# A change to a kernel

A Trainium2 kernel in raw Bass. Each change is traced through the code before it is run; then its result is given, and at the end why.

## The inputs

From the reference program:

~~~python
kernel_name = 'mk_macaron_d2_jaxref_r8_3be298'
~~~

The reference program's inputs, by name, type and shape:

~~~text
L0_attn_x: float32 [1, 1024, 256]
L0_attn_Wq: float32 [256, 256]
L0_attn_bq: float32 [256]
L0_attn_Wk: float32 [256, 256]
L0_attn_bk: float32 [256]
L0_attn_Wv: float32 [256, 256]
L0_attn_bv: float32 [256]
L0_attn_Wo: float32 [256, 256]
L0_attn_bo: float32 [256]
L0_ffn_w1: float32 [1024, 256]
L0_ffn_b1: float32 [1024]
L0_ffn_w2: float32 [256, 1024]
L0_ffn_b2: float32 [256]
L1_attn_in_proj_weight: float32 [1024, 256]
L1_attn_conv1d_weight: float32 [512, 4]
L1_attn_x_proj_weight: float32 [160, 512]
L1_attn_dt_proj_weight: float32 [512, 128]
L1_attn_dt_proj_bias: float32 [512]
L1_attn_A_log: float32 [512, 16]
L1_attn_D: float32 [512]
L1_attn_out_proj_weight: float32 [256, 512]
L1_ffn_centroids: float32 [16, 256]
L1_ffn_gate_bias: float32 [16]
L1_ffn_wg_s: float32 [256, 256]
L1_ffn_wu_s: float32 [256, 256]
L1_ffn_wd_s: float32 [256, 256]
L1_ffn_wg: float32 [16, 256, 128]
L1_ffn_wu: float32 [16, 256, 128]
L1_ffn_wd: float32 [16, 128, 256]
~~~

## The kernel

This version passes the check below. Parts that the changes do not touch are left out, as marked.

~~~python
from contextlib import ExitStack
import numpy as np
import concourse.bass as bass
from concourse import mybir
F = mybir.dt.float32
R = mybir.dt.float32r
BF = mybir.dt.bfloat16
U32 = mybir.dt.uint32
ALU = mybir.AluOpType
ACT = mybir.ActivationFunctionType
AX = mybir.AxisListType.X
P = 128
S = 1024
D = 256
NT = S // P
CH = 512
NCH = S // CH
TC = CH // P
FF = 1024
NH = 16
DI = 512
DN = 16
NE = 16
EPS = 1e-5
NB = (2 * S + NE * (P - 1)) // P
WB = 4
RW = D + 4
NROW = 1 + 2 * S + NB * P
CONST = {}
# ... lines 30 to 34 left out
NCONST = _at
class Sig:
    def __init__(self, sem, keys, step=1):
        self.sem, self.step = sem, step
        self.no = {k: i + 1 for i, k in enumerate(keys)}
        self.n = 0
        assert len(self.no) == len(keys)
    def at(self, *k):
        return self.sem, self.step * self.no[k]
    def inc(self, *k):
        self.n += 1
        assert self.no[k] == self.n, (k, self.no[k], self.n)
        return self.sem, self.step
class Own:
    def __init__(self, sem):
        self.sem, self.n = sem, 0
    def inc(self):
        self.n += 1
        return self.sem, 1
    def at(self):
        return self.sem, self.n
class Area:
    def __init__(self, t, n):
        self.t, self.n, self.at = t, n, 0
    def take(self, n):
        a = self.at
        self.at += n
        assert self.at <= self.n, (self.at, self.n)
        return self.t[:, a:a + n]
def norm_steps(s, ch):
    yield [("stat", s, ch, 0)]
    yield [("stat", s, ch, 1)]
    yield [("rstd", s, ch)]
    yield [("nrm", s, ch, 0)]
    yield [("nrm", s, ch, 1)]
    if (s, ch) == (5, 0):
        for k in range(2):
            yield [("tr1", s, ch, k), ("xn", s, ch, k)]
        return
    yield [("tr", s, ch)]
    yield [("xn", s, ch, 0)]
    yield [("xn", s, ch, 1)]
# ... lines 77 to 81 left out
    for ch in range(NCH):
        after = norm_steps(s, 1) if ch == 0 else norm_steps(s + 1, 0)
# ... lines 84 to 92 left out
def values_steps(ch):
    for n in range(2):
        yield [("vj", ch, n), ("vadd", ch, n)]
def off_groups(ch, i):
    w = (ch * TC + i) * P
    units = []
    for c0, n in ((0, min(w, CH)), (CH, w - CH)):
        if n > 0:
            hpb = 2 if n <= 256 else 1
            units += [(h0, c0, n, hpb) for h0 in range(0, 4, 2 * hpb)]
    return units
def maxima_steps(ch, g):
    for i in range(TC):
        if i % 2 == 0:
            yield [("diag", ch, g, i)]
        for j in range(len(off_groups(ch, i))):
            yield [("off", ch, g, i, j)]
    yield [("mx", ch, g)]
    yield [("mtt", ch, g)]
LAG = 2
# ... lines 113 to 129 left out
def takes(seg):
    x, *a = seg[0]
    if x == "sc":
        return len(seg) * (0.1 + 0.00075 * (CH - max(0, (a[2] - a[0] * TC) * P)))
    if x == "off":
        _, _, n, hpb = off_groups(a[0], a[2])[a[3]]
        return 0.2 + 0.001 * 2 * hpb * n
    return {"diag": 1.3, "mx": 0.8}.get(x, 0.0)
def by_time(streams, needs):
    streams, stand = [list(s) for s in streams], set()
    while any(streams):
        ready = [s for s in streams if s and all(n in stand for x in s[0][1] for n in needs.get(x, []))]
        _, seg = min(ready, key=lambda s: s[0][0]).pop(0)
        stand.update(seg)
        yield seg
def spread(segs, a, b):
    total, t, out = sum(takes(s) for s in segs), 0.0, []
    for s in segs:
        out.append((a + (b - a) * t / total, s))
        t += takes(s)
    return out
# ... lines 151 to 167 left out
    def turned(w, u, at):
        return [(at, [("pj", 1, w, u), ("rp1", 1, w, u)]), (at + 3, [("rp2", 1, w, u)])]
    maxima, heads, ends, t = [], [], {}, 0.0
    for ch, g in groups:
# ... lines 172 to 176 left out
    done, over = 0.0, {}
    for k, (ch, g) in enumerate(groups):
        segs = list(heads_steps(ch, g))
        a = max(ends[ch, g] + 4, done)
        done = a + 1.1 * sum(takes(s) for s in segs)
# ... lines 182 to 186 left out
    heads.sort(key=lambda s: s[0])
# ... lines 188 to 205 left out
PAIRS = [(b, min(NB, b + 2)) for b in range(0, NB, 2)]
GROUPS = [(a, min(NB, a + WB)) for a in range(0, NB, WB)]
MW = [("in", 0, 1536), ("in", 1536, 2048), ("xp", 0, 768), ("dt", 0, 512), ("outw", 0, 1024)]
# ... lines 209 to 252 left out
def use(step, out, parts=1):
    return [[step + ((v,) if parts > 1 else ())] for v in range(parts)] + [[out]]
def dt_side(ch):
    side = [[[("xc2", ch, m)]] for m in range(4)]
    side += [use(("xdt", ch), ("dts", ch), 3), use(("xbc", ch), ("bct", ch), 3), use(("trb", ch), ("btx", ch))]
    for m in range(4):
        side += [use(("dt", ch, m), ("dta", ch, m)), [[("dte", ch, m)]]]
    side += [[[("dtl", ch)] + [("du", ch, m) for m in range(4)]]]
    return side + [use(("tru", ch, i), ("dut", ch, i)) for i in range(TC)]
def leave_side():
    side = [use(("mo", 0, i), ("mox", 0, i), 3) for i in range(TC)]
    for seg in norm_steps(5, 0):
        side.append([[x] for x in seg] if seg[0][0] == "tr1" else [seg])
    return side
def enter_alone():
    def conv(ch, h, *taps):
        return [("conv", ch, h, w) for w in taps]
    def proj(ch, *tiles):
        return [("in", ch, m) for m in tiles]
    stat0, stat1, rstd, nrm0, nrm1, tr, xn0, xn1 = norm_steps(4, 1)
    yield proj(0, 0) + stat0 + stat1 + rstd + proj(0, 1) + conv(0, 0, 0) + proj(0, 2, 3) + conv(0, 0, 1, 2, 3)
    yield proj(0, 4) + [("silu", 0, 0)] + proj(0, 5) + nrm0 + nrm1 + tr + conv(0, 1, 0, 1) + xn0 + xn1
    yield proj(0, 6, 7) + conv(0, 1, 2, 3)
    yield [("xc2", 0, 0), ("xc2", 0, 1), ("silu", 0, 1)] + proj(1, 0, 1, 2, 3) + [("xc2", 0, 2), ("xc2", 0, 3)]
    yield [("xdt", 0, v) for v in range(3)] + conv(1, 0, 0) + [("xbc", 0, v) for v in range(3)] + [("dts", 0)] + conv(1, 0, 1)
    yield [("dt", 0, 0), ("dt", 0, 1)] + proj(1, 4) + [("bct", 0), ("dta", 0, 0), ("trb", 0), ("dt", 0, 2)] + proj(1, 5) + conv(1, 0, 2)
    yield [("dta", 0, 1), ("dt", 0, 3)] + proj(1, 6) + conv(1, 0, 3) + [("dta", 0, 2)] + proj(1, 7) + conv(1, 1, 0)
    yield [("dta", 0, 3), ("btx", 0)] + conv(1, 1, 1) + [("dte", 0, m) for m in range(4)] + conv(1, 1, 2, 3) + [("dtl", 0)]
    yield [("spB", 0, 1), ("stB", 0, 1), ("spC", 0, 0), ("stC", 0, 0), ("dg", 0, 0), ("silu", 1, 0), ("silu", 1, 1)]
    for m in range(4):
        yield [("du", 0, m), ("tru", 0, m), ("dut", 0, m)]
UNITS = [(2 * p + j, m) for p in range(DN // 2) for m in range(4) for j in range(2)]
GIVE, SUM, KEEP = 1, 3, 3
def state_steps(sides):
    sides = [list(s) for s in sides]
    units = [(ch, n, m) for ch in range(NCH) for n, m in UNITS]
    pairs = [(ch, n) for ch in range(NCH) for n in range(0, DN, 2)]
    held = []
    out = [("bringC", 0, 1)]
    n_units = len(units)
    for k in range(n_units + SUM + 4):
        u = k % 8
        side = sides[0] or (sides[1] if k >= len(UNITS) + 8 else [])
        if k < n_units:
            ch, n, m = units[k]
            out += [("ea", ch, n, m), ("bm" if n % 2 else "pb", ch, n, m), ("scan", ch, n, m)]
            if k // 8 + 1 < len(pairs):
                c2, up = pairs[k // 8 + 1]
                out += {0: [("spB", c2, up + 1)], 1: [("stB", c2, up + 1)], 4: [("dg", c2, up)],
                        5: [("spC", c2, up)], 6: [("stC", c2, up)]}.get(u, [])
        if 0 <= k - GIVE < n_units:
            out.append(("cm", *units[k - GIVE]))
        if 0 <= k - KEEP < len(UNITS):
            out.append(("keep", *units[k - KEEP]))
        if k > 8 and u == 1 and k < n_units:
            out.append(("bringC", *units[k][:2]))
        if 0 <= k - SUM < n_units:
            out.append(("ya", *units[k - SUM]))
        for late, x in ((SUM + 1, "gate"), (SUM + 2, "ghi"), (SUM + 3, "glo")):
            if 0 <= k - late < n_units and units[k - late][1] == DN - 1:
                out.append((x, units[k - late][0], units[k - late][2]))
        if held:
            out += held.pop(0)
        elif side and (len(side[0]) == 1 or u == 1 or (len(side[0]) == 2 and u in (2, 3, 6))):
            held = list(side.pop(0))
            out += held.pop(0)
        yield out
        out = []
    for last in held:
        yield last
    assert not any(sides)
def mamba_steps():
    yield from enter_alone()
    yield from state_steps((dt_side(1), leave_side()))
    yield [("wld",), ("mol",)]
def steps():
    stat0, stat1, rstd, nrm0, nrm1, tr, xn0, xn1 = (seg[0] for seg in norm_steps(0, 0))
    out = [("load",), ("abs", 0), stat0, stat1, ("sum", 0), rstd, ("cut", 0), ("abs", 1), nrm0, nrm1, tr, ("quant", 0), xn0, xn1,
           ("sum", 1), ("cut", 1), ("quant", 1), ("const",)]
    for part in (ffn_steps(0), attention_steps(), [[("late",)]], ffn_steps(1), moe_steps(0), mamba_steps(), moe_steps(1)):
        for seg in part:
            out += seg
    return out + [("out",)]
def build(nc, d):
    plan = steps()
# ... lines 338 to 340 left out
    def of(name, *more):
        return [k + (m,) for k in args[name] for m in more] if more else args[name]
    ctx = ExitStack()
    with ctx:
        def sb(name, shape, dt):
            return ctx.enter_context(nc.sbuf_tensor(name, shape, dt))
        def sig(name, keys, step=1):
            return Sig(ctx.enter_context(nc.semaphore(name)), keys, step)
        def own(name):
            return Own(ctx.enter_context(nc.semaphore(name)))
        pe, act, dve, pool, sp = nc.tensor, nc.scalar, nc.vector, nc.gpsimd, nc.sync
        PS = ctx.enter_context(nc.psum_tensor("PS", [P, 8, 512], F))
        X = sb("X", [P, NT, D], F)
        C = sb("C", [P, NCONST], F)
# ... lines 355 to 357 left out
        with nc.sbuf_tensor("XN", [P, 2, 2, NCH, CH], R) as XN:
            pass
        XNF = sb("XNF", [P, 2, 2, NCH, CH], F)
        HOT = sb("HOT", [P, 32], R)
        NEG = sb("NEG", [P, 128], R)
        TRI = sb("TRI", [P, 2 * P], BF)
        SM = sb("SM", [P, 320], F)
        CN = sb("CN", [P, 64], R)
        early = ExitStack()
        NRA, NFA = 22528, 17792
        RA = early.enter_context(nc.sbuf_tensor("RA", [P, NRA], R))
        FA = early.enter_context(nc.sbuf_tensor("FA", [P, NFA], F))
        GX = [nc.dram_tensor(f"GX{u}", [NB * P, RW], F, kind="Internal").ap() for u in range(2)]
        GY = nc.dram_tensor("GY", [NROW, D], F, kind="Internal").ap()
        def cst(name):
            a, n = CONST[name]
            return C[:, a:a + n]
        ident = cst("ident")
# ... lines 376 to 380 left out
        def bank(i):
            return PS[:, i, :]
        def xn(k, ch, a=0, b=CH):
            return XN[:, 0, k, ch, a:b], XN[:, 1, k, ch, a:b]
        def three(a, b):
            return [(a[0], b[0]), (a[1], b[0]), (a[0], b[1])]
        def group(out, pairs, start=True, stop=True, skip=False):
            for i, (a, b) in enumerate(pairs):
                last = pe.matmul(out, a, b, start=start and i == 0, stop=stop and i == len(pairs) - 1, skip_group_check=skip)
            return last
        def turn_over(out, in_):
            return pe.matmul(out, in_, ident, start=True, stop=True, is_transpose=True)
# ... lines 393 to 444 left out
        def pair(*use):
            k = pair_no[use]
            return PS[:, 2 * (k % 2):2 * (k % 2) + 2, :]
# ... lines 448 to 470 left out
        sad = sig("s_sadd", of("sadd"))
# ... lines 472 to 481 left out
        e4e = [sig(f"s_e4_out{i}", [k for k in of("e4") if k[1] % 2 == i]) for i in range(2)]
        bck = [sig(f"s_back{i}", [(u, b) for u in range(2) for b in range(NB) if b // 2 % 2 == i], 16) for i in range(2)]
        yld = ldr + [sig(f"s_yload{h}", [k for k in of("yload") if k[1] == h], 16) for h in range(2, NT // 2)]
        cmb = sig("s_comb", of("comb"))
        mwl = [sig(f"s_ld_mw{i}", [(k,) for k in range(len(MW)) if k % 2 == i], 16) for i in range(2)]
        mws = sig("s_mw", of("mws"))
        ind, ine = sig("s_in", of("in")), sig("s_in_out", of("in"))
        pre = sig("s_conv_pad", [(ch,) for ch in range(NCH)])
        cvd = sig("s_conv", [(ch, 2 * h + v) for ch, h in of("silu") for v in range(2)])
        sld = sig("s_silu", [(ch, 2 * h + v) for ch, h in of("silu") for v in range(2)])
        xcd = sig("s_xc2", of("xc2"))
        xdd, xbd2 = (sig(n_, [x[1:2] for x in plan if x[0] == w and x[2] == 2]) for n_, w in (("s_xdt", "xdt"), ("s_xbc", "xbc")))
        dth, dtl = sig("s_dt_hi", of("dts")), sig("s_dt_lo", of("dts"))
        bch, bcl = sig("s_bc_hi", of("bct")), sig("s_bc_lo", of("bct"))
        dtm = sig("s_dt", of("dt"))
        dab, drl = sig("s_dt_abs", of("dta")), sig("s_dt_relu", [(m,) for m in range(4)])
        dln = sig("s_dt_ln", of("dtl", 0, 1, 2, 3))
        dud = sig("s_du", of("du"))
        spb, stb = sig("s_bspread", of("spB")), sig("s_bstore", of("stB"))
        trb, btc, btd = sig("s_b_tr", of("trb")), sig("s_b_copy", of("btx")), sig("s_b_turned", of("btx"))
        tru, dut = sig("s_du_tr", of("tru")), sig("s_du_turned", of("dut"))
        dgd = sig("s_diag", of("dg"))
        spc, stc = sig("s_cspread_even", of("spC")), sig("s_cstore", of("stC"))
        brc = sig("s_cspread_odd", of("bringC"))
        ead, scd = sig("s_ea", of("ea")), sig("s_scan", of("scan"))
        pbd, bmd = sig("s_b_pe", of("pb")), sig("s_b_pool", of("bm"))
        cma, cmb_ = [sig(f"s_cm{j}", [k for k in of("cm") if k[1] % 2 == j]) for j in range(2)]
        kpd = sig("s_keep", of("keep"))
        yad = sig("s_ya", of("ya"))
        def cmd(ch, n, m):
            return (cmb_ if n % 2 else cma).at(ch, n, m)
# ... lines 513 to 515 left out
        mol, mlx = sig("s_mol", [(i,) for i in range(TC)]), sig("s_mol_x", [(i,) for i in range(TC)])
# ... lines 517 to 524 left out
        for ch in range(NCH):
# ... lines 526 to 535 left out
        V = FA[:, 0:4096].rearrange("p (t n) -> p t n", t=8)
        rope = [FA[:, 4096 + i * S:4096 + i * S + S] for i in range(2)]
        ra, fa = Area(RA[:, 6144:], NRA - 6144), Area(FA[:, 6144:], NFA - 3072 - 6144)
        KT = ra.take(8 * S).rearrange("p (j n) -> p j n", j=8)
        QT = ra.take(8 * CH).rearrange("p (j n) -> p j n", j=8)
        stage = [[ra.take(CH) for _ in range(2)] for _ in range(2)]
        MT = [ra.take(CH) for _ in range(2)]
        Mhl = ra.take(TC * 8).rearrange("p (t n) -> p t n", t=TC)
        Mh, Ml = (Mhl.rearrange("p t (r s j) -> p t r s j", r=2, s=2)[:, :, :, s_, :] for s_ in range(2))
        PT = [fa.take(CH) for _ in range(12)]
# ... lines 546 to 552 left out
        for ch in range(NCH):
# ... lines 554 to 558 left out
        WE = sb("WE", [P, NE * 768], F)
        with nc.sbuf_tensor("RB", [P, NRA2], R) as RB:
            pass
        RBF = sb("RBF", [P, NRA2], F)
        FB = sb("FB", [P, NFA2], F)
# ... lines 564 to 576 left out
        WS = [[ra.take(768) for _ in range(2)] for _ in range(2)]
        HS = [[ra.take(CH) for _ in range(2)] for _ in range(3)]
# ... lines 579 to 594 left out
        def t8(n):
            return small.take(NT * n).rearrange("p (t e) -> p t e", t=NT)
# ... lines 597 to 605 left out
        for ch in range(NCH):
            tmp[4, ch], st[4, ch] = [b[:, 0:D] for b in bufs], st4[ch]
        ra, fa = Area(RB, 8704), Area(FB, NFA2 - 3072)
        MWO = {}
# ... lines 610 to 614 left out
        DT = [ra.take(CH) for _ in range(2)]
        BCt = ra.take(CH)
        wa = Area(WE, NE * 768)
        xrs = [a_.take(4 * 516).rearrange("p (m n) -> p m n", m=4) for a_ in (wa, fa)]
        xc, sz, dl, uu = zip(*[[a_.take(4 * CH).rearrange("p (m n) -> p m n", m=4) for _ in range(4)] for a_ in (wa, fa)])
# ... lines 620 to 626 left out
        diag = [inw.take(TC * P) for _ in range(3)]
# ... lines 628 to 631 left out
        BT = [inw.take(TC * 16).rearrange("p (t n) -> p t n", t=TC) for _ in range(NCH)]
        DUT0 = xrs[0].rearrange("p m n -> p (m n)")[:, 0:TC * CH].rearrange("p (t n) -> p t n", t=TC)
        DUT = [[xrs[0].rearrange("p m n -> p (m n)")[:, i * CH:i * CH + CH] for i in range(TC)],
# ... lines 635 to 641 left out
        cw = cst("cw")
# ... lines 643 to 753 left out
        def tensor_program():
# ... lines 755 to 771 left out
            def claim_ring(use):
                if ring_prev[use]:
                    name, *key = ring_prev[use]
                    if name == "sc":
                        pe.wait_ge(*exd.at(*key))
                    elif name == "fin":
                        pe.wait_ge(*fnd.at(*key))
                    else:
                        pe.wait_ge(*oxd.at(*key))
                return bank(ring_bank[use])
            regs = {}
            for x, *a in plan:
                if x == "sum":
                    i, = a
                    if i == 0:
                        pe.wait_ge(*pset.at("ones"))
                    pe.wait_ge(*asum.at(i))
                    pe.matmul(bank(i)[:, 0:1], ones1, SM[:, i * 4:i * 4 + 1], start=True, stop=True).then_inc(*qsum.inc(i))
                elif x == "tr":
                    s, ch = a
# ... lines 792 to 804 left out
                        pe.wait_ge(*xno.at(s, 0, 1))
                    elif (s, ch) in ((1, 0), (3, 0)):
                        pe.wait_ge(*xno.at(s - 1, 1, 1))
                    for i in range(TC):
                        if i % 2 == 0:
                            pe.wait_ge(*nrm.at(s, ch, i // 2))
                        for k in range(2):
# ... lines 812 to 822 left out
                elif x == "up":
                    u, ch, f = a
                    if f == 0:
                        pe.wait_ge(*xno.at(2 * u, ch, 1))
                        if u == ch == 0:
                            pe.wait_ge(*wq.at(0))
                    if f > 1:
# ... lines 830 to 883 left out
                    def score(out, ii, hh, c0, c1, start, stop):
                        r = slice(64 * (hh % 2), 64 * (hh % 2) + 64)
                        return pe.matmul(out, QT[r, 2 * g + hh // 2, ii * P:ii * P + P], KT[r, 2 * g + hh // 2, c0:c1], start=start, stop=stop, skip_group_check=True)
# ... lines 887 to 937 left out
                elif x == "oproj":
                    ch, i = a
                    bk = claim_ring((x, ch, i))
                    AT = [XN[:, s_, :, ch, :] for s_ in range(2)]
                    A = [[v[:, k, i * P:i * P + P] for v in AT] for k in range(2)]
                    if i == 0:
                        pe.wait_ge(*atl.at(ch))
                    group(bk[:, 0:D], [q for k in range(2) for q in three(A[k], [w[:, k, :] for w in Wo])]).then_inc(*opd.inc(ch, i))
                elif x == "route":
                    u, ch = a
                    s = 3 + 2 * u
                    if ch == 0 and u == 0:
                        pe.wait_ge(*cen.at())
                        pe.wait_ge(*xad.at(1, 1))
                    pe.wait_ge(*xno.at(s, ch, 1))
                    group(bank(ch)[0:16, :], [q for k in range(2) for q in three([w[:, k, :] for w in Cn], xn(k, ch))]).then_inc(*rtd.inc(x, u, ch))
                elif x == "top":
                    u, ch = a
# ... lines 956 to 958 left out
                    t.then_inc(*rtd.inc(x, u, ch))
                elif x == "rank":
                    u, = a
                    pe.wait_ge(*hotd.at(u))
                    bk = bank(2)
                    for t in range(NT):
                        group(bk[:, t * 16:t * 16 + 16], [(TRI[:, P:2 * P], mb[:, v, :]) for v in range(t)] + [(TRI[:, 0:P], mb[:, t, :])])
                    group(bk[:, 128:144], [(TRI[:, P:2 * P], mb[:, v, :]) for v in range(NT)]).then_inc(*rkd.inc(u))
                elif x == "sgu":
                    u, n, ch = a
# ... lines 969 to 993 left out
                elif x == "e1":
                    u, pi = a
                    b0, b1 = PAIRS[pi]
                    gi = b0 // WB
                    bk = bank(4 * (pi % 2))
                    if pi % 2 == 0:
                        pe.wait_ge(*fet[gi % 2].at(u, gi))
                    if pi == 0:
                        pe.wait_ge(*sad.at(u))
                    if pi > 1:
                        pe.wait_ge(*e1c.at(u, pi - 2))
                    for b in range(b0, b1):
# ... lines 1006 to 1040 left out
                elif x == "e4":
# ... lines 1042 to 1045 left out
                    if pi > 1:
                        pe.wait_ge(*e4e[pi % 2].at(u, pi - 2))
                    for v, b in zip(regs.pop((u, pi)), range(b0, b1)):
                        m = pe.matmul(bk[:, (b - b0) * D:(b - b0) * D + D], hts[pi % 2][:, (b - b0) * P:(b - b0) * P + P], WE[:, bass.ds(v + 512, 256)], start=True, stop=True)
                    m.then_inc(*e4m.inc(u, pi))
                elif x == "in":
                    ch, m = a
                    if m == 0:
                        pe.wait_ge(*xno.at(4, ch, 1))
                        if ch == 0:
                            pe.wait_ge(*mws.at(1))
                            pe.wait_ge(*e4e[1].at(0, len(PAIRS) - 1 - len(PAIRS) % 2))
                    k = ind.no[ch, m] - 1
                    if k > 3:
                        pe.wait_ge(*ine.at(*of("in")[k - 4]))
                    group(bank(k % 4), [q for kk_ in range(2) for q in three([w[:, kk_, m * P:m * P + P] for w in W3], xn(kk_, ch))]).then_inc(*ind.inc(ch, m))
                elif x in ("xdt", "xbc"):
# ... lines 1063 to 1087 left out
                elif x == "tru":
# ... lines 1089 to 1097 left out
                    for v, (m, j) in enumerate(tiles):
                        t = turn_over(bk[:, v * P:v * P + P], uu[ch][:, m, j * P:j * P + P])
                    t.then_inc(*tru.inc(ch, i))
                elif x in ("spB", "spC"):
                    ch, n = a
                    h = n if x == "spB" else 16 + n
                    pe.matmul(claim7(x, ch, n), HOT[:, h:h + 1].broadcast_to([P, P]), BCs[ch], start=True, stop=True).then_inc(*(spb if x == "spB" else spc).inc(ch, n))
                elif x == "bringC":
                    ch, n = a
                    if ch == 0 and n == 1:
                        pe.wait_ge(*dut.at(0, TC - 1))
                    if n > 1:
                        pe.wait_ge(*cmb_.at(ch, n - 2, 3))
                    elif ch:
                        pe.wait_ge(*cmb_.at(0, DN - 1, 3))
                    pe.matmul(bank(6), HOT[:, 16 + n:17 + n].broadcast_to([P, P]), BCs[ch], start=True, stop=True).then_inc(*brc.inc(ch, n))
                elif x == "pb":
                    ch, n, m = a
                    k = scd.no[ch, n, m] - 1
                    if n == m == 0:
                        pe.wait_ge(*dut.at(ch, TC - 1))
                    if m == 0:
                        pe.wait_ge(*dgd.at(ch, n))
                    if k > 1:
                        pe.wait_ge(*scd.at(*of("scan")[k - 2]))
                    dg = diag[(dgd.no[ch, n] - 1) % 3]
                    for i in range(TC):
                        t = pe.matmul(bank(4 + k % 2)[:, i * P:i * P + P], DUT[ch][i][:, m * P:m * P + P], dg[:, i * P:i * P + P], start=True, stop=True)
                    t.then_inc(*pbd.inc(ch, n, m))
                elif x == "ya":
                    ch, n, m = a
# ... lines 1129 to 1160 left out
        ring7 = [x for x in fills if x not in early7 and x[0] not in ("xn",)]
        def bank7(*here):
            return bank(4 + early7.index(here) % 4) if here in early7 else bank(7)
        def emptied(use, here):
            name, *key = use
            out, done = after7[name]
            assert plan.index((out, *key)) < plan.index(here if here in plan else here + (0,))
            pe.wait_ge(*(drl.at(key[1]) if name == "dt" and key[0] == 0 else done.at(*key)))
        def wait7(*here):
            k = ring7.index(here)
            for use in ring7[k - 1:k] if k else early7[-4:]:
                emptied(use, here)
        def claim7(*here):
            if here not in early7:
                wait7(*here)
            elif early7.index(here) > 3:
                emptied(early7[early7.index(here) - 4], here)
            return bank7(*here)
        exp_own = {}
        def scalar_program():
            for x, *a in plan:
# ... lines 1182 to 1264 left out
                elif x == "e4" and a[1] % 2:
# ... lines 1266 to 1268 left out
                    if pi > 3:
                        act.wait_ge(*bck[pi % 2].at(u, PAIRS[pi - 4][1] - 1))
                    elif u:
                        act.wait_ge(*cmb.at(0, NT - 1))
                    act.activation(yout[pi % 4][:, 0:w], bank(4 * (pi % 2) + 3)[:, 0:w], ACT.Copy).then_inc(*e4e[1].inc(u, pi))
                elif x == "An":
                    act.activation(An, cst("Alog"), ACT.Exp).then_inc(*a_own.inc())
                    exp_own["An"] = a_own.at()
                elif x == "in":
                    ch, m = a
                    act.wait_ge(*ind.at(ch, m))
                    bk = bank((ind.no[ch, m] - 1) % 4)
                    if m < 4:
                        if m == 0:
                            act.wait_ge(*pre.at(ch))
                        act.activation(xrs[ch][:, m, 3:515], bk, ACT.Copy).then_inc(*ine.inc(ch, m))
                    else:
                        act.activation(sz[ch][:, m - 4, :], bk, ACT.Silu).then_inc(*ine.inc(ch, m))
                elif x == "silu":
                    ch, h = a
                    for m in (2 * h, 2 * h + 1):
                        act.wait_ge(*cvd.at(ch, m))
                        act.activation(xc[ch][:, m, :], xc[ch][:, m, :], ACT.Silu).then_inc(*sld.inc(ch, m))
                elif x == "dts":
                    ch, = a
                    act.wait_ge(*xdd.at(ch))
                    act.activation(DT[0], bank7("xdt", ch), ACT.Copy).then_inc(*dth.inc(ch))
                elif x == "bct":
                    ch, = a
# ... lines 1298 to 1307 left out
                elif x == "btx":
                    ch, = a
                    act.wait_ge(*trb.at(ch))
                    act.activation(BTh, bank7("trb", ch).rearrange("p (t n) -> p t n", t=TC)[:, :, 0:64], ACT.Copy).then_inc(*btc.inc(ch))
                elif x == "dut":
                    ch, i = a
                    act.wait_ge(*tru.at(ch, i))
                    to = DUT0[:, :, i * P:i * P + P] if ch == 0 else DUT[ch][i]
                    from_ = bank7("tru", ch, i)
                    act.activation(to, from_ if ch else from_.rearrange("p (t n) -> p t n", t=TC), ACT.Copy).then_inc(*dut.inc(ch, i))
                elif x == "dte":
                    ch, m = a
                    act.wait_ge(*dab.at(ch, m))
                    act.activation(dl[ch][:, m, :], dl[ch][:, m, :], ACT.Exp, scale=-1.0).then_inc(*a_own.inc())
                    exp_own[ch, m] = a_own.at()
                elif x == "dtl":
# ... lines 1324 to 1327 left out
                elif x == "stB":
# ... lines 1329 to 1331 left out
                    if k > 1:
                        act.wait_ge(*bmd.at(*of("stB")[k - 2], 3))
                    act.activation(bs[k % 2], bank7("spB", ch, n), ACT.Copy).then_inc(*stb.inc(ch, n))
                elif x == "stC":
                    ch, n = a
                    k = stc.no[ch, n] - 1
                    act.wait_ge(*spc.at(ch, n))
                    if k > 1:
                        act.wait_ge(*cma.at(*of("stC")[k - 2], 3))
                    act.activation(Cs[k % 2], bank7("spC", ch, n), ACT.Copy).then_inc(*stc.inc(ch, n))
                elif x == "dg":
                    ch, n = a
                    k = dgd.no[ch, n] - 1
                    if n == 0:
                        act.wait_ge(*btd.at(ch))
                    if k > 2:
                        act.wait_ge(*pbd.at(*of("dg")[k - 3], 3))
                    for i in range(TC):
                        t = act.activation(diag[k % 3][:, i * P:i * P + P], ident, ACT.Identity, scale=BT[ch][:, i, n:n + 1])
                    t.then_inc(*dgd.inc(ch, n))
                elif x == "ea":
                    ch, n, m = a
                    k = ead.no[ch, n, m] - 1
                    if n == 0:
                        act.wait_ge(*dud.at(ch, m))
                    if n % 2:
                        if k > 1:
                            act.wait_ge(*scd.at(*of("scan")[k - 2]))
                        else:
                            act.wait_ge(*dut.at(0, TC - 1))
                        to = bank(4 + k % 2)
                    else:
                        if k > 5:
                            act.wait_ge(*scd.at(*of("scan")[k - 6]))
                        to = asb[(k // 2) % 3]
                    act.activation(to, dl[ch][:, m, :], ACT.Exp, scale=An[:, 16 * m + n:16 * m + n + 1]).then_inc(*ead.inc(ch, n, m))
                elif x == "keep":
                    ch, n, m = a
# ... lines 1370 to 1377 left out
        def vector_program():
            def split(hi, lo, src):
                dve.tensor_copy(hi, src).then_inc(*d_own.inc())
                dve.wait_ge(*d_own.at())
                return dve.tensor_tensor(lo, src, hi.bitcast(F), ALU.subtract)
            for x, *a in plan:
# ... lines 1384 to 1394 left out
                elif x == "quant":
                    i, = a
                    Q = (W1Q, W2Q)[i]
# ... lines 1398 to 1694 left out
                elif x == "in":
                    ch, m = a
                    if m == 0:
                        if ch:
                            dve.wait_ge(*ine.at(0, 3))
                            dve.tensor_copy(xrs[1][:, :, 0:3], xrs[0][:, :, 512:515]).then_inc(*pre.inc(1))
                        else:
                            dve.memset(xrs[0][:, :, 0:3], 0.0).then_inc(*pre.inc(0))
                elif x == "conv":
                    ch, h, w = a
                    xr = xrs[ch]
                    if w:
                        dve.wait_ge(*d_own.at())
                    elif h == 0:
                        dve.wait_ge(*pre.at(ch))
                    for m in (2 * h, 2 * h + 1):
                        v, c_ = xc[ch][:, m, :], cw[:, 4 * m + w:4 * m + w + 1]
                        if w == 0:
                            dve.wait_ge(*ine.at(ch, m))
                            t = dve.tensor_scalar(v, xr[:, m, 0:512], c_, None, ALU.mult)
                        else:
# ... lines 1716 to 1733 left out
                    dve.tensor_tensor(DT[1], bank7("xdt", ch), DT[0].bitcast(F), ALU.subtract).then_inc(*dtl.inc(ch))
# ... lines 1735 to 1739 left out
                    dve.tensor_tensor(bc[32:64, :], bank7("xbc", ch)[32:64, :], bc[32:64, :].bitcast(F), ALU.subtract).then_inc(*bcl.inc(ch))
# ... lines 1741 to 1744 left out
                elif x == "du":
# ... lines 1746 to 1748 left out
                    if ch == 0:
                        dve.wait_ge(*drl.at(m))
                    dve.tensor_tensor(v, v, u, ALU.add).then_inc(*d_own.inc())
                    dve.wait_ge(*d_own.at())
                    dve.tensor_tensor(u, v, xc[ch][:, m, :], ALU.mult).then_inc(*dud.inc(ch, m))
                elif x == "scan":
                    ch, n, m = a
                    k = scd.no[ch, n, m] - 1
                    i = 16 * m + n
                    bk = bank(4 + k % 2)
                    dve.wait_ge(*ead.at(ch, n, m))
                    if n % 2:
                        dve.wait_ge(*bmd.at(ch, n, m))
                    else:
                        dve.wait_ge(*pbd.at(ch, n, m))
                    if k > 4:
                        old_ch, *was = of("scan")[k - 5]
# ... lines 1766 to 1807 left out
        def gpsimd_program():
            for x, *a in plan:
# ... lines 1810 to 1886 left out
                elif x == "back":
                    u, pi = a
                    b0, b1 = PAIRS[pi]
                    pool.wait_ge(*idc.at(u, b0 // WB))
                    pool.wait_ge(*e4e[pi % 2].at(u, pi))
                    if pi > 1:
                        pool.wait_ge(*bck[pi % 2].at(u, PAIRS[pi - 2][1] - 1))
                    for b in range(b0, b1):
                        pool.indirect_dma_start(GY, bass.IndirectOffsetOnAxis(ap=ids[:, b:b + 1], axis=0), yout[pi % 4][:, (b - b0) * D:(b - b0) * D + D], None).then_inc(*bck[pi % 2].inc(u, b))
                elif x == "bm":
                    ch, n, m = a
                    k = bmd.no[ch, n, m] - 1
                    if n == 1:
                        pool.wait_ge(*dud.at(ch, m))
                    if m == 0:
                        pool.wait_ge(*stb.at(ch, n))
                    if k > 1:
                        pool.wait_ge(*scd.at(*of("bm")[k - 2]))
                    pool.tensor_tensor(sbb[k % 2], uu[ch][:, m, :], bs[(stb.no[ch, n] - 1) % 2], ALU.mult).then_inc(*bmd.inc(ch, n, m))
                elif x == "cm" and a[1] % 2 == 0:
# ... lines 1907 to 1919 left out
def layout(i):
    f = np.float32
    x = np.asarray(i["L0_attn_x"])[0]
    def kt(w, k):
        return np.ascontiguousarray(w.reshape(k, P, -1).transpose(1, 0, 2))
# ... lines 1925 to 1934 left out
    rope = np.concatenate([np.tile(np.repeat(np.concatenate([a_, b_], axis=1).T, 4, axis=0), (2, 1)) for a_, b_ in ((cos, cos), (-sin, sin))], axis=1)
# ... lines 1936 to 1939 left out
    def rows(v):
        return np.broadcast_to(np.asarray(v)[None, :], (P, len(v)))
    def cols(v, k):
        return np.asarray(v).reshape(k, P, -1).transpose(1, 0, 2).reshape(P, -1)
# ... lines 1944 to 1977 left out
def kernel(**inputs):
# ... lines 1979 to 1983 left out
    for k, v in arrays.items():
        d[k[3:]] = nc.dram_tensor(k, v.shape, mybir.dt.from_np(v.dtype), kind="ExternalInput").ap()
    d["out"] = nc.dram_tensor("out", (P, NT, D), F, kind="ExternalOutput").ap()
# ... lines 1987 to 1991 left out
~~~

## The check

Each version is built for the chip and then run in the instruction-level simulator with its race detector on. The run must end, and the outputs must be finite and agree with the reference within bounds. A version can fail by a data race, a semaphore race, a deadlock, NaN or inf, wrong values, a read of memory that it has not written, or a refusal by the build. The simulator fills memory that was never written with NaN and refuses most reads of bytes that still belong to an earlier tile.

## Change 1, to the kernel above

~~~diff
--- before.py
+++ after.py
@@ -61,6 +61,7 @@
         self.at += n
         assert self.at <= self.n, (self.at, self.n)
         return self.t[:, a:a + n]
+IDLE_TURN = {(2, 0): 16, (3, 1): 4, (4, 0): 20, (5, 1): 5}
 def norm_steps(s, ch):
     yield [("stat", s, ch, 0)]
     yield [("stat", s, ch, 1)]
@@ -274,13 +275,13 @@
     yield proj(0, 4) + [("silu", 0, 0)] + proj(0, 5) + nrm0 + nrm1 + tr + conv(0, 1, 0, 1) + xn0 + xn1
     yield proj(0, 6, 7) + conv(0, 1, 2, 3)
     yield [("xc2", 0, 0), ("xc2", 0, 1), ("silu", 0, 1)] + proj(1, 0, 1, 2, 3) + [("xc2", 0, 2), ("xc2", 0, 3)]
-    yield [("xdt", 0, v) for v in range(3)] + conv(1, 0, 0) + [("xbc", 0, v) for v in range(3)] + [("dts", 0)] + conv(1, 0, 1)
-    yield [("dt", 0, 0), ("dt", 0, 1)] + proj(1, 4) + [("bct", 0), ("dta", 0, 0), ("trb", 0), ("dt", 0, 2)] + proj(1, 5) + conv(1, 0, 2)
-    yield [("dta", 0, 1), ("dt", 0, 3)] + proj(1, 6) + conv(1, 0, 3) + [("dta", 0, 2)] + proj(1, 7) + conv(1, 1, 0)
-    yield [("dta", 0, 3), ("btx", 0)] + conv(1, 1, 1) + [("dte", 0, m) for m in range(4)] + conv(1, 1, 2, 3) + [("dtl", 0)]
-    yield [("spB", 0, 1), ("stB", 0, 1), ("spC", 0, 0), ("stC", 0, 0), ("dg", 0, 0), ("silu", 1, 0), ("silu", 1, 1)]
+    yield conv(1, 0, 0) + conv(1, 1, 0) + [("xdt", 0, v) for v in range(3)] + [("dts", 0)] + proj(1, 4) + [("inz", 4)] + conv(1, 0, 1)
     for m in range(4):
-        yield [("du", 0, m), ("tru", 0, m), ("dut", 0, m)]
+        yield [("dt", 0, m), ("dta", 0, m)]
+    yield proj(1, 5, 6, 7) + conv(1, 0, 2) + [("dte", 0, m) for m in range(4)] + conv(1, 0, 3)
+    yield [("xbc", 0, v) for v in range(3)] + conv(1, 1, 1, 2, 3) + [("dtl", 0), ("bct", 0), ("trb", 0), ("spB", 0, 1), ("spC", 0, 0)]
+    yield [("inz", m) for m in (5, 6, 7)] + [("du", 0, 0), ("tru", 0, 0), ("du", 0, 1), ("btx", 0), ("tru", 0, 1), ("stB", 0, 1), ("stC", 0, 0), ("dg", 0, 0)]
+    yield [("silu", 1, 0), ("silu", 1, 1), ("du", 0, 2), ("dut", 0, 0), ("tru", 0, 2), ("du", 0, 3), ("dut", 0, 1), ("tru", 0, 3), ("dut", 0, 2), ("dut", 0, 3)]
 UNITS = [(2 * p + j, m) for p in range(DN // 2) for m in range(4) for j in range(2)]
 GIVE, SUM, KEEP = 1, 3, 3
 def state_steps(sides):
@@ -487,6 +488,7 @@
         mws = sig("s_mw", of("mws"))
         ind, ine = sig("s_in", of("in")), sig("s_in_out", of("in"))
         pre = sig("s_conv_pad", [(ch,) for ch in range(NCH)])
+        cv0 = sig("s_conv_first", [(m,) for m in range(4)])
         cvd = sig("s_conv", [(ch, 2 * h + v) for ch, h in of("silu") for v in range(2)])
         sld = sig("s_silu", [(ch, 2 * h + v) for ch, h in of("silu") for v in range(2)])
         xcd = sig("s_xc2", of("xc2"))
@@ -496,15 +498,15 @@
         dtm = sig("s_dt", of("dt"))
         dab, drl = sig("s_dt_abs", of("dta")), sig("s_dt_relu", [(m,) for m in range(4)])
         dln = sig("s_dt_ln", of("dtl", 0, 1, 2, 3))
-        dud = sig("s_du", of("du"))
+        dud = sig("s_du", [(x[1:] if x[0] == "du" else ("turned", x[2])) for x in plan if x[0] == "du" or x[:2] == ("dut", 0)])
         spb, stb = sig("s_bspread", of("spB")), sig("s_bstore", of("stB"))
         trb, btc, btd = sig("s_b_tr", of("trb")), sig("s_b_copy", of("btx")), sig("s_b_turned", of("btx"))
-        tru, dut = sig("s_du_tr", of("tru")), sig("s_du_turned", of("dut"))
-        dgd = sig("s_diag", of("dg"))
+        tru, dut = sig("s_du_tr", of("tru")), sig("s_du_turned", [k for k in of("dut") if k[0]])
+        dgd = sig("s_diag", of("dg")[1:])
         spc, stc = sig("s_cspread_even", of("spC")), sig("s_cstore", of("stC"))
         brc = sig("s_cspread_odd", of("bringC"))
         ead, scd = sig("s_ea", of("ea")), sig("s_scan", of("scan"))
-        pbd, bmd = sig("s_b_pe", of("pb")), sig("s_b_pool", of("bm"))
+        pbd, bmd = sig("s_b_pe", of("pb")), sig("s_b_pool", [("diag",)] + of("bm"))
         cma, cmb_ = [sig(f"s_cm{j}", [k for k in of("cm") if k[1] % 2 == j]) for j in range(2)]
         kpd = sig("s_keep", of("keep"))
         yad = sig("s_ya", of("ya"))
@@ -779,6 +781,9 @@
                     else:
                         pe.wait_ge(*oxd.at(*key))
                 return bank(ring_bank[use])
+            def busy(out, n):
+                for _ in range(n):
+                    pe.matmul(out, TRI[:, P:2 * P], TRI[:, 0:P].unsqueeze(1).broadcast_to([P, 4, P]), start=True, stop=True)
             regs = {}
             for x, *a in plan:
                 if x == "sum":
@@ -805,6 +810,12 @@
                         pe.wait_ge(*xno.at(s, 0, 1))
                     elif (s, ch) in ((1, 0), (3, 0)):
                         pe.wait_ge(*xno.at(s - 1, 1, 1))
+                    if (s, ch) in IDLE_TURN:
+                        if (s, ch) == (4, 0):
+                            pe.wait_ge(*yld[0].at(0, 0))
+                        elif s == 5:
+                            pe.wait_ge(*mlx.at(TC - 1))
+                        busy(out[0], IDLE_TURN[s, ch])
                     for i in range(TC):
                         if i % 2 == 0:
                             pe.wait_ge(*nrm.at(s, ch, i // 2))
@@ -823,6 +834,8 @@
                 elif x == "up":
                     u, ch, f = a
                     if f == 0:
+                        if u == 1 and ch == 0:
+                            busy(bank(4), 6)
                         pe.wait_ge(*xno.at(2 * u, ch, 1))
                         if u == ch == 0:
                             pe.wait_ge(*wq.at(0))
@@ -941,6 +954,8 @@
                     AT = [XN[:, s_, :, ch, :] for s_ in range(2)]
                     A = [[v[:, k, i * P:i * P + P] for v in AT] for k in range(2)]
                     if i == 0:
+                        if ch:
+                            busy(bk, 7)
                         pe.wait_ge(*atl.at(ch))
                     group(bk[:, 0:D], [q for k in range(2) for q in three(A[k], [w[:, k, :] for w in Wo])]).then_inc(*opd.inc(ch, i))
                 elif x == "route":
@@ -949,6 +964,8 @@
                     if ch == 0 and u == 0:
                         pe.wait_ge(*cen.at())
                         pe.wait_ge(*xad.at(1, 1))
+                    if ch:
+                        busy(bank(ch), 5)
                     pe.wait_ge(*xno.at(s, ch, 1))
                     group(bank(ch)[0:16, :], [q for k in range(2) for q in three([w[:, k, :] for w in Cn], xn(k, ch))]).then_inc(*rtd.inc(x, u, ch))
                 elif x == "top":
@@ -959,8 +976,9 @@
                     t.then_inc(*rtd.inc(x, u, ch))
                 elif x == "rank":
                     u, = a
+                    bk = bank(2)
+                    busy(bk, 7)
                     pe.wait_ge(*hotd.at(u))
-                    bk = bank(2)
                     for t in range(NT):
                         group(bk[:, t * 16:t * 16 + 16], [(TRI[:, P:2 * P], mb[:, v, :]) for v in range(t)] + [(TRI[:, 0:P], mb[:, t, :])])
                     group(bk[:, 128:144], [(TRI[:, P:2 * P], mb[:, v, :]) for v in range(NT)]).then_inc(*rkd.inc(u))
@@ -996,10 +1014,11 @@
                     b0, b1 = PAIRS[pi]
                     gi = b0 // WB
                     bk = bank(4 * (pi % 2))
+                    if pi == 0:
+                        pe.wait_ge(*sad.at(u))
+                        busy(bk, 24)
                     if pi % 2 == 0:
                         pe.wait_ge(*fet[gi % 2].at(u, gi))
-                    if pi == 0:
-                        pe.wait_ge(*sad.at(u))
                     if pi > 1:
                         pe.wait_ge(*e1c.at(u, pi - 2))
                     for b in range(b0, b1):
@@ -1051,10 +1070,12 @@
                 elif x == "in":
                     ch, m = a
                     if m == 0:
+                        if ch == 0:
+                            pe.wait_ge(*e4e[1].at(0, len(PAIRS) - 1 - len(PAIRS) % 2))
+                            busy(bank(0), 6)
                         pe.wait_ge(*xno.at(4, ch, 1))
                         if ch == 0:
                             pe.wait_ge(*mws.at(1))
-                            pe.wait_ge(*e4e[1].at(0, len(PAIRS) - 1 - len(PAIRS) % 2))
                     k = ind.no[ch, m] - 1
                     if k > 3:
                         pe.wait_ge(*ine.at(*of("in")[k - 4]))
@@ -1105,7 +1126,7 @@
                 elif x == "bringC":
                     ch, n = a
                     if ch == 0 and n == 1:
-                        pe.wait_ge(*dut.at(0, TC - 1))
+                        pe.wait_ge(*dud.at("turned", TC - 1))
                     if n > 1:
                         pe.wait_ge(*cmb_.at(ch, n - 2, 3))
                     elif ch:
@@ -1115,12 +1136,12 @@
                     ch, n, m = a
                     k = scd.no[ch, n, m] - 1
                     if n == m == 0:
-                        pe.wait_ge(*dut.at(ch, TC - 1))
+                        pe.wait_ge(*(dut.at(ch, TC - 1) if ch else dud.at("turned", TC - 1)))
                     if m == 0:
-                        pe.wait_ge(*dgd.at(ch, n))
+                        pe.wait_ge(*(dgd.at(ch, n) if ch or n else bmd.at("diag")))
                     if k > 1:
                         pe.wait_ge(*scd.at(*of("scan")[k - 2]))
-                    dg = diag[(dgd.no[ch, n] - 1) % 3]
+                    dg = diag[of("dg").index((ch, n)) % 3]
                     for i in range(TC):
                         t = pe.matmul(bank(4 + k % 2)[:, i * P:i * P + P], DUT[ch][i][:, m * P:m * P + P], dg[:, i * P:i * P + P], start=True, stop=True)
                     t.then_inc(*pbd.inc(ch, n, m))
@@ -1165,7 +1186,12 @@
             name, *key = use
             out, done = after7[name]
             assert plan.index((out, *key)) < plan.index(here if here in plan else here + (0,))
-            pe.wait_ge(*(drl.at(key[1]) if name == "dt" and key[0] == 0 else done.at(*key)))
+            if key[0] == 0 and name == "dt":
+                pe.wait_ge(*drl.at(key[1]))
+            elif key[0] == 0 and name == "tru":
+                pe.wait_ge(*dud.at("turned", key[1]))
+            else:
+                pe.wait_ge(*done.at(*key))
         def wait7(*here):
             k = ring7.index(here)
             for use in ring7[k - 1:k] if k else early7[-4:]:
@@ -1274,8 +1300,8 @@
                 elif x == "An":
                     act.activation(An, cst("Alog"), ACT.Exp).then_inc(*a_own.inc())
                     exp_own["An"] = a_own.at()
-                elif x == "in":
-                    ch, m = a
+                elif x == "inz" or x == "in" and (a[0] == 0 or a[1] < 4):
+                    ch, m = a if x == "in" else (1, *a)
                     act.wait_ge(*ind.at(ch, m))
                     bk = bank((ind.no[ch, m] - 1) % 4)
                     if m < 4:
@@ -1284,6 +1310,11 @@
                         act.activation(xrs[ch][:, m, 3:515], bk, ACT.Copy).then_inc(*ine.inc(ch, m))
                     else:
                         act.activation(sz[ch][:, m - 4, :], bk, ACT.Silu).then_inc(*ine.inc(ch, m))
+                elif x == "conv" and a[0] == 1 and a[2] == 0:
+                    act.wait_ge(*pre.at(1))
+                    for m in (2 * a[1], 2 * a[1] + 1):
+                        act.wait_ge(*ine.at(1, m))
+                        act.activation(xc[1][:, m, :], xrs[1][:, m, 0:512], ACT.Identity, scale=cw[:, 4 * m:4 * m + 1]).then_inc(*cv0.inc(m))
                 elif x == "silu":
                     ch, h = a
                     for m in (2 * h, 2 * h + 1):
@@ -1309,12 +1340,10 @@
                     ch, = a
                     act.wait_ge(*trb.at(ch))
                     act.activation(BTh, bank7("trb", ch).rearrange("p (t n) -> p t n", t=TC)[:, :, 0:64], ACT.Copy).then_inc(*btc.inc(ch))
-                elif x == "dut":
+                elif x == "dut" and a[0] == 1:
                     ch, i = a
                     act.wait_ge(*tru.at(ch, i))
-                    to = DUT0[:, :, i * P:i * P + P] if ch == 0 else DUT[ch][i]
-                    from_ = bank7("tru", ch, i)
-                    act.activation(to, from_ if ch else from_.rearrange("p (t n) -> p t n", t=TC), ACT.Copy).then_inc(*dut.inc(ch, i))
+                    act.activation(DUT[ch][i], bank7("tru", ch, i), ACT.Copy).then_inc(*dut.inc(ch, i))
                 elif x == "dte":
                     ch, m = a
                     act.wait_ge(*dab.at(ch, m))
@@ -1339,9 +1368,9 @@
                     if k > 1:
                         act.wait_ge(*cma.at(*of("stC")[k - 2], 3))
                     act.activation(Cs[k % 2], bank7("spC", ch, n), ACT.Copy).then_inc(*stc.inc(ch, n))
-                elif x == "dg":
+                elif x == "dg" and a != [0, 0]:
                     ch, n = a
-                    k = dgd.no[ch, n] - 1
+                    k = dgd.no[ch, n]
                     if n == 0:
                         act.wait_ge(*btd.at(ch))
                     if k > 2:
@@ -1358,7 +1387,7 @@
                         if k > 1:
                             act.wait_ge(*scd.at(*of("scan")[k - 2]))
                         else:
-                            act.wait_ge(*dut.at(0, TC - 1))
+                            act.wait_ge(*dud.at("turned", TC - 1))
                         to = bank(4 + k % 2)
                     else:
                         if k > 5:
@@ -1700,10 +1729,12 @@
                             dve.tensor_copy(xrs[1][:, :, 0:3], xrs[0][:, :, 512:515]).then_inc(*pre.inc(1))
                         else:
                             dve.memset(xrs[0][:, :, 0:3], 0.0).then_inc(*pre.inc(0))
-                elif x == "conv":
+                elif x == "conv" and (a[0] == 0 or a[2]):
                     ch, h, w = a
                     xr = xrs[ch]
-                    if w:
+                    if ch and w == 1:
+                        dve.wait_ge(*cv0.at(2 * h + 1))
+                    elif w:
                         dve.wait_ge(*d_own.at())
                     elif h == 0:
                         dve.wait_ge(*pre.at(ch))
@@ -1751,6 +1782,10 @@
                     dve.tensor_tensor(v, v, u, ALU.add).then_inc(*d_own.inc())
                     dve.wait_ge(*d_own.at())
                     dve.tensor_tensor(u, v, xc[ch][:, m, :], ALU.mult).then_inc(*dud.inc(ch, m))
+                elif x == "dut" and a[0] == 0:
+                    _, i = a
+                    dve.wait_ge(*tru.at(0, i))
+                    dve.tensor_copy(DUT0[:, :, i * P:i * P + P], bank7("tru", 0, i).rearrange("p (t n) -> p t n", t=TC)).then_inc(*dud.inc("turned", i))
                 elif x == "scan":
                     ch, n, m = a
                     k = scd.no[ch, n, m] - 1
@@ -1893,6 +1928,11 @@
                         pool.wait_ge(*bck[pi % 2].at(u, PAIRS[pi - 2][1] - 1))
                     for b in range(b0, b1):
                         pool.indirect_dma_start(GY, bass.IndirectOffsetOnAxis(ap=ids[:, b:b + 1], axis=0), yout[pi % 4][:, (b - b0) * D:(b - b0) * D + D], None).then_inc(*bck[pi % 2].inc(u, b))
+                elif x == "dg" and a == [0, 0]:
+                    pool.wait_ge(*btd.at(0))
+                    for i in range(TC):
+                        t = pool.tensor_scalar(diag[0][:, i * P:i * P + P], ident, BT[0][:, i, 0:1], None, ALU.mult)
+                    t.then_inc(*bmd.inc("diag"))
                 elif x == "bm":
                     ch, n, m = a
                     k = bmd.no[ch, n, m] - 1
~~~

### Trace

1. Hunks in order.
 - `IDLE_TURN` is added. `enter_alone` is reordered, with new `("inz", m)` steps.
 - New semaphore `s_conv_first`. `dud` also counts chunk-0 `dut`; `dut` keeps chunk 1. `dgd` drops its first key and `bmd` gains `("diag",)` in front.
 - `busy` writes whole banks from TRI in `tr`, `up` (bank 4), `oproj`, `route` (bank 1), `rank` (bank 2), `e1` (bank 0) and `in` (bank 0). Some waits move.
 - PE waits for `bringC`, `pb` and `emptied` are renamed.
 - Chunk-1 conv tap 0 moves DVE to ACT, chunk-0 `dut` moves ACT to DVE, and `dg(0,0)` moves ACT to Pool.

2. `inz`. `ine` has keys in `of("in")` order. ACT now increments (1,0) to (1,3) at `in`, then 4 to 7 at `inz`, in that order, so `Sig.inc` holds. PE `in(1,4)` has k=12, bank 0, and waits for `ine(1,0)`. `in(1,5)` waits for (1,1) and `in(1,7)`, k=15, for (1,3). None needs an `inz`, so the late inz 5 to 7 cannot close a cycle. Banks 0 to 3 hold projections until ACT reads them. The accumulation's own claim of those banks is left out.

3. Tap 0. ACT waits `pre.at(1)` and its own `ine(1,m)`, then writes `xc[1][:, m]`, counts m=0,1 then 2,3. DVE tap 1 waits `cv0.at(2*h+1)`: 2 for h=0, 4 for h=1. It also reads `xrs[1]`, whose three pad columns are DVE's own and whose body is ACT's; ACT had waited for both before cv0 rose. Taps 2 and 3 wait `d_own`. `silu(1,h)` waits `cvd`, whose key order is unchanged. An ACTIVATE computes func(scale*in+bias), with a per-partition scale operand (the Trainium skill, "ScalarE: Activation LUTs"), so the product is the same.

4. Bank rotation. If `early7` covers the entry fills, the new order is xdt 0, dt 1 to 4, xbc 5, trb 6, spB 7, spC 8, tru 9 to 12. dt3 needs dts; xbc needs dta0, trb dta1, spB dta2 and spC dta3. tru0 needs bct, tru1 needs btx, tru2 needs stB, tru3 needs stC. Each consumer stands before its claimer in the plan, including `("btx", 0)` before `("tru", 0, 1)`. The asserts hold.

5. Does moving `dut` to DVE deadlock? DVE runs du0, du1, btx part, du2, dut0, du3, dut1, dut2, dut3. dut0 waits tru0, which needs du0 and bct. tru1 needs btx, already behind. tru2 needs du2 and stB; tru3 needs du3 and stC. No arrow points forward. `dud` counts du0=1, du1=2, du2=3, turned0=4, du3=5, turned1=6, turned2=7, turned3=8, all on DVE in this order. `DUT0` covers `xrs[0]`, whose remaining chunk-0 readers (taps and the pad copy) precede on DVE and are covered by its wait for `cv0`, which ACT raises only after `pre.at(1)`. `pb`, `bringC` and `ea` wait for turned3, value 8.

6. `dg`. (0,0) goes to Pool. ACT's first is (0,2), `dgd.no`=1, k=1, slot 1; PE computes `of("dg").index`=1. The last has k=15, slot 0, on both sides. Did ACT lose the wait on `btd(0)`, since n is 2? ACT `ea(0,1,0)` at k=1 waits turned3; the path is DVE btx, `btd`, PE tru1, DVE dut1, `dud` if trb's release is `btd`; in any case DVE is a strict FIFO, and btx precedes dut3 there. `dg(0,2)` is emitted at k=4, so BT is complete.

7. Pool's write of `diag[0]` lies in `inw`. Could a PE read of weights still be active? `btd(0)` follows ACT's btx, which follows trb on PE; trb is behind `in(1,7)`. MATMULs complete in program order (the Trainium skill, "TensorE: Matmul & The Clock Gate"). Pool operands are SBUF fp32 with a [P,1] scalar. PE `pb(0,0,0)` waits `bmd.at("diag")`=1. Pool's increment order is diag, then bm.

8. The shifted `bmd` numbers reach `bm`, whose `k = bmd.no[ch, n, m] - 1` stays. First bm: no=2, k=1, slot 1. Second: k=2, waits for scan of `of("bm")[0]`, slot 0. Third: k=3, waits for bm[1]'s scan, slot 1. Last: k=N for N entries, index N-2 is legal. So it waits one scan more tightly than two slots need; scan(0,1,0) needs only bmd=2, hence no cycle.
 Does the scan read the same slot? The line choosing `sbb` there is left out. Indexed by `bmd.no`, it shifts together. Indexed by the scan's own k//2, the first odd scan would read `sbb[0]` while Pool filled `sbb[1]`, giving wrong or stale values. The printed code uses the signal number for `bs` (`stb.no`) and formerly for `diag`. This remains open.

9. Another `bmd` user: stB waits `bmd.at(*..., 3)` by key, so it shifts correctly. `cm` does not wait on `bmd`.

10. `busy`. Moving operand is TRI broadcast to 4x128 bf16 columns, 512 outputs, one bank, start=True. The has_written bits are cleared, then the real group starts with its own first flag. Nothing reads the filler. TRI's writer is left out; rank already reads it, but the first filler is at `oproj` (1,0), earlier.

11. Bank owners under filler. `oproj` runs after `claim_ring`: closed by its wait. `e1` writes bank 0 after `sad`, which now stands ahead of `fet`; both precede e1 in their producers' work, so the swap has no cycle. `in` writes bank 0 after the last odd `e4e`, formerly after `xno(4,0,1)` too. `tr(4,1)` runs while banks 0 to 3 carry projections, which suggests norm 4 turns elsewhere; `out` itself is left out.

12. `up` at bank 4, `route` at bank 1 and `rank` at bank 2 run before their waits. Their former last readers lie partly in left-out plan parts. A live reader there would be a race, as the engines are not arbitrated (the Trainium skill, "PSUM — Partial Sum Buffer"). No printed line shows one. In `rank` the assignment of `bk` precedes `busy`, so the name is defined.

13. `tr` waits: `yld[0].at(0,0)` is a load upstream of norm 4, and `mlx.at(TC-1)` precedes norm (5,1). Both are producers earlier in the data flow, so neither hangs.

14. Weighing. All printed counters, slots and waits of the reordered entry agree. The riskiest new access is ACT's read of BT for `dg(0,2)`, closed by `pe/act` waiting turned3 in `act.wait_ge(*dud.at("turned", TC - 1))`. What remains open is the unseen `sbb` slot in scan and the fillers of banks 1, 2 and 4. The forecast is a pass, with moderate confidence.

Verdict before the run: it passes the check (chance of passing: 64 in 100).

### Result

The version passed the check.

## Why change 1 passed

A near version failed with a data race:

~~~text
PsumBankConflict: PSUM bank conflict (core 0): PE WRITE(PS) and the earlier DVE READ(PS) both use PSUM bank 6, partitions 0-31, and nothing orders them: the earlier instruction is DVE instruction #856 and engine PE is only synchronized with DVE instructions through #853.
Prior Instruction I-9725 : DVE TensorTensor wait:S[s_mol]>=3 out=[dt.float32@X_set+1536:[[2048, 128], [1, 256]]] in=[dt.float32@PS_set+3072:[[4096, 128], [1, 256]], dt.float32@X_set+1536:[[2048, 128], [1, 256]]] op=AluOpType.add  update:S[s_mol_x]++1
[cut]
~~~

From that version to this one:

~~~diff
--- before.py
+++ after.py
@@ -814,4 +814,6 @@
                         if (s, ch) == (4, 0):
                             pe.wait_ge(*yld[0].at(0, 0))
+                        elif s == 5:
+                            pe.wait_ge(*mlx.at(TC - 1))
                         busy(out[0], IDLE_TURN[s, ch])
                     for i in range(TC):
~~~

The easiest place to break is the filler before the turn at norm (5, 1). `busy(out[0], IDLE_TURN[s, ch])` makes PE write a bank before the first `pe.wait_ge(*nrm.at(s, ch, i // 2))`. In the kernel before the change, that wait came before any write of the turn. One `rstd` per chunk stands between the stats and `nrm`, so it very likely also covered the residual adds.

The filler has no such cover. The line `pe.wait_ge(*mlx.at(TC - 1))` replaces it: with keys 0 to 3, it waits for `s_mol_x` to reach 4.

The near version differs only by lacking that wait. Its message names a DVE add with `S[s_mol]>=3` and `update:S[s_mol_x]++1`, so the third of four. It reads PS offset 3072 = 6 × 512, bank 6, and X offset 1536 = 6 × 256, token tile 6. PE was synchronized with DVE only through #853, and the read is #856. The PE instruction is not named; it is likely the filler.

The deciding rule is the message's: two engines on one bank and quadrant must be ordered. The Trainium skill, "PSUM — Partial Sum Buffer", says the same and calls the overlap a hardware error. On a chip: not run.

The trace in hindsight. The forecast was right, but the decisive wait was tested only for a hang. Step 13 says "so neither hangs", which is true, and never asks what the filler overwrites: that wait orders it behind the fourth `s_mol_x` count.

Step 14 is false in "The riskiest new access is ACT's read of BT": it is the filler's write at (5, 1), which raced on bank 6 without the wait. Step 12 covers banks 1, 2 and 4 and leaves bank 6 out.

The recounts of steps 4 to 8 hold: `turned` 3 is 8, the first `bm` has k=1, the last `dg` has slot 0. For the simulator, the pass settles the doubts about the TRI writer and the fillers. Steps 8, 10, 11 and 12 rested on left-out lines, and step 11's remark on `tr(4,1)` was a guess.

To carry over. When filler matmuls are put ahead of a wait, take each filler's PSUM bank and find the last access to it, read or write, of every other engine. Check that waits covering the completion of those accesses stand before the filler, since the wait below it no longer protects the bank.
